# A change to a kernel

A Trainium2 kernel in raw Bass. Each change is traced through the code before it is run; then its result is given, and at the end why.

## The inputs

From the reference program:

~~~python
kernel_name = 'mk_adaln_d1_jaxref_r8_b07b06'
~~~

The reference program's inputs, by name, type and shape:

~~~text
L0_attn_x: float32 [4, 1024, 128]
L0_attn_A_log: float32 [128, 16]
L0_attn_B_param: float32 [128, 16]
L0_attn_C_param: float32 [128, 16]
L0_attn_log_dt: float32 [128]
L0_attn_in_w: float32 [256, 128]
L0_attn_in_b: float32 [256]
L0_attn_out_w: float32 [128, 128]
L0_attn_out_b: float32 [128]
L0_attn_ln_g: float32 [128]
L0_attn_ln_b: float32 [128]
L0_ffn_W_proj: float32 [128, 128]
L0_ffn_b_proj: float32 [128]
L0_ffn_W_gate: float32 [128, 8]
L0_ffn_W1: float32 [8, 128, 512]
L0_ffn_b1: float32 [8, 512]
L0_ffn_ln1_g: float32 [8, 512]
L0_ffn_ln1_b: float32 [8, 512]
L0_ffn_W2: float32 [8, 512, 128]
L0_ffn_b2: float32 [8, 128]
L0_ffn_ln_g: float32 [128]
L0_ffn_ln_b: float32 [128]
L0_c: float32 [4, 128]
L0_wmod: float32 [128, 768]
~~~

## The kernel

This version passes the check below. Parts that the changes do not touch are left out, as marked.

~~~python
import concourse.bass as bass
from concourse import mybir
from contextlib import ExitStack
FP32 = mybir.dt.float32
BF16 = mybir.dt.bfloat16
I32 = mybir.dt.int32
ALU = mybir.AluOpType
ACT = mybir.ActivationFunctionType
AX = mybir.AxisListType
P = 128
B, L, D = 4, 1024, 128
NS = 16
IC = L // P
NT = B * IC
HT = IC // 2
N = B * L
E, H = 8, 512
KC = H // P
CAPACITY = int(2.0 * N / E)
MAX_TILES = N // P + E - 1
QD = 32
JQ = P // QD
LN_EPS = 1e-5
LOG_LO = -18.420680743952367
PJ = D + E
RING = 3
AHEAD = 5
TRING = 6
class Steps:
    def __init__(self, eng, sem):
        self.eng, self.sem, self.base, self.n = eng, sem, 0, 0
    def mark(self, ins):
        ins.then_inc(self.sem, 1)
        self.n += 1
        return self.now()
    def now(self):
        return self.base + self.n
    def settle(self, upto=None):
        self.eng.wait_ge(self.sem, self.now() if upto is None else upto)
    def enter(self, i, per):
        self.start, self.per = self.base + self.n, per
        self.base, self.n = self.start + i * per, 0
    def leave(self, rounds):
        assert self.n == self.per, (self.n, self.per)
        self.base, self.n = self.start + rounds * self.per, 0
def adaln_program(nc, x, A_log, B_param, C_param, log_dt, in_w, in_b, out_w, out_b, ln_g, ln_b,
                  W_proj, b_proj, W_gate, W1, b1, ln1_g, ln1_b, W2, b2, f_ln_g, f_ln_b, c, wmod, out):
    k_pad = nc.dram_tensor("k_pad", [D, 2 * P], FP32, kind="Internal").ap()
    la_rows = nc.dram_tensor("la_rows", [D, NS], FP32, kind="Internal").ap()
    xf_rows = nc.dram_tensor("xf_rows", [N, D], FP32, kind="Internal").ap()
    y_rows = nc.dram_tensor("y_rows", [N, D], FP32, kind="Internal").ap()
    ctx = ExitStack()
    with ctx:
        def sb(name, shape, dt=FP32):
            return ctx.enter_context(nc.sbuf_tensor(name, shape, dt))
        def sem(name):
            return ctx.enter_context(nc.semaphore(name))
        X = sb("X", [P, B, IC, D])
        Hh = sb("Hh", [P, B, IC, D])
        U = sb("U", [P, IC, B, D])
        Z = sb("Z", [P, IC, B, D])
        BIG = sb("BIG", [P, TRING * 4 * JQ * P])
        T = BIG[:, :].rearrange("p (s g j r) -> p s g j r", s=TRING, g=4, j=JQ)
        W1s = BIG[:, 0:E * H].rearrange("p (e h) -> p e h", e=E)
        W2s = BIG[:, E * H:2 * E * H].rearrange("p (e k d) -> p e k d", e=E, k=KC)
        SBk = sb("SBk", [P, QD, JQ, IC * B])
        V = sb("V", [P, QD, P])
        Wst = sb("Wst", [P, (D + 1) * NS])
        XF = U[:, :, :, :].rearrange("p a b d -> p (a b) d")
        KN = SBk[:, 0:NS].rearrange("p g j m -> p g (j m)")
        NR = sb("NR", [P, IC, D])
        NTt = sb("NTt", [P, IC, P])
        YT2 = V[:, 0:IC, :]
        YS = sb("YS", [P, 2, 4, P])
        St = sb("St", [P, IC, QD, B])
        Stmp = sb("Stmp", [P, QD, B])
        MOD = sb("MOD", [P, B, 4, D])
        GT = YS[:, 0]
        GT2 = YS[:, 1]
        GL = sb("GL", [P, B, D])
        GLB = sb("GLB", [P, B, D])
# ... lines 82 to 86 left out
        AL = sb("AL", [P, NS])
        BP = sb("BP", [P, NS])
        CP = sb("CP", [P, NS])
        LD = sb("LD", [P, 1])
        EA = sb("EA", [P, NS])
        DT = sb("DT", [P, 1])
        LA32 = sb("LA32", [P, QD])
        CB32 = sb("CB32", [P, QD])
        LAT = sb("LAT", [P, QD])
        CBT = sb("CBT", [P, QD])
        AQ = sb("AQ", [P, QD])
        KP = sb("KP", [P, 2 * P])
# ... lines 99 to 117 left out
        WPG = sb("WPG", [P, PJ])
        WPB = sb("WPB", [P, B, PJ])
        row_in = sb("row_in", [3, 2 * D])
        row_out = sb("row_out", [3, D])
        row_pj = sb("row_pj", [3, PJ])
        row_pb = sb("row_pb", [3, B * PJ])
        part_in = sb("part_in", [3, 2 * D], BF16)
        part_out = sb("part_out", [3, D], BF16)
        part_pb = sb("part_pb", [3, B * PJ], BF16)
# ... lines 127 to 135 left out
        BR = BIG[0:3, 2 * E * H:2 * E * H + (E * H + E * D) // 2].bitcast(BF16)
# ... lines 137 to 146 left out
        LG = flat_w[:, 0:NT * E].rearrange("p (t e) -> p t e", e=E)
# ... lines 148 to 172 left out
        OR = flat_s[:, 0:NT * P // 2].bitcast(BF16).rearrange("p (t r) -> p t r", t=NT)
        OT = flat_s[:, NT * P // 2:NT * P // 2 + NT * 3 * MAX_TILES // 2].bitcast(BF16).rearrange(
# ... lines 175 to 185 left out
        NH = flat_v[:, 0:RING * H].rearrange("p (u h) -> p u h", u=RING)
        AT = flat_v[:, RING * H:2 * RING * H].rearrange("p (u k q) -> p u k q", u=RING, k=KC)
        XG = flat_v[:, 2 * RING * H:2 * RING * H + RING * D].rearrange("p (u d) -> p u d", u=RING)
        XT = flat_v[:, 2 * RING * H + RING * D:2 * RING * (H + D)].rearrange("p (u d) -> p u d", u=RING)
        FO = flat_w[:, NT * E:NT * E + RING * D].rearrange("p (u d) -> p u d", u=RING)
# ... lines 191 to 194 left out
        PS = ctx.enter_context(nc.psum_tensor("PS", [P, 8, 512], FP32))
# ... lines 196 to 218 left out
        s_aq = sem("chunk_decay_ready")
# ... lines 220 to 224 left out
        s_me = sem("modulation_copied")
# ... lines 226 to 228 left out
        s_wge = sem("router_weight_copied")
        s_r2 = sem("projection_bias_products")
        s_r2e = sem("projection_weights_ready")
        s_gl = sem("final_gates_ready")
        s_b3 = sem("bias_parts_ready")
# ... lines 234 to 237 left out
        s_vh = sem("modulated_variances_ready")
        s_rh = sem("modulated_rstds_ready")
        s_nb = sem("norm_shifts_ready")
        s_var1 = sem("hidden_variance_ready")
        s_rsd1 = sem("hidden_rstd_ready")
        s_n = sem("norm_rows_ready")
        s_tp = sem("rows_transposed")
        s_nt = sem("transposes_copied")
        s_uz = sem("in_products")
        s_uze = sem("in_products_used")
        s_sin = sem("chunk_inputs")
        s_st = sem("chunk_states_ready")
        s_sbd = sem("block_states_ready")
        s_in = sem("conv_inside_done")
        s_y = sem("conv_bank_done")
        s_ys = sem("conv_bank_copied")
        s_yt = sem("conv_bank_transposed")
        s_yz = sem("gated_bank_ready")
        s_tp2 = sem("gated_rows_transposed")
        s_nt2 = sem("gated_transposes_copied")
        s_op = sem("out_products")
        s_tp3 = sem("norm2_rows_transposed")
        s_nt3 = sem("norm2_transposes_copied")
        s_pj = sem("projections")
        s_pje = sem("projections_copied")
        s_xf = sem("projected_rows_in_dram")
        s_w12 = sem("expert_weights_loaded")
        s_yzr = sem("expert_rows_zeroed")
        s_m = sem("assignment_ready")
        s_cnt = sem("counts_ready")
# ... lines 268 to 273 left out
        s_g = [sem(f"rows_gathered{u}") for u in range(RING)]
        s_xp = sem("gathered_transposed")
        s_xt = sem("gathered_transpose_copied")
        s_h = sem("hidden_ready")
        s_nh = sem("hidden_normed")
        s_hp = sem("hidden_transposed")
        s_a = sem("gelu_ready")
        s_o = sem("expert_out")
        s_f = sem("expert_rows_ready")
        s_sc = [sem(f"rows_scattered{u}") for u in range(RING)]
        s_x1 = sem("x1_ready")
        s_x1b = sem("x1_shifted")
        s_yl = [sem(f"expert_rows_loaded{b}") for b in range(B)]
        s_res = sem("result_ready")
        s_out = sem("result_stored")
        s_dve = sem("dve_steps")
        s_pool = sem("pool_steps")
        def pb_product(b):
            return PS[0:3, 0, 0:PJ] if b == B - 1 else PS[0:3, 1, 64 + b * PJ:64 + b * PJ + PJ]
        def bc(ap, shape):
            return ap.to_broadcast(shape)
        block = ctx.enter_context(nc.Block())
        @block.sync
        def _(sp):
            with nc.allow_non_contiguous_dma("small vectors"):
                for dst, src in ((AL[:], A_log), (LD[:], log_dt.rearrange("(d a) -> d a", a=1)),
                                 (BP[:], B_param), (CP[:], C_param)):
                    sp.dma_start(dst, src).then_inc(s_ssm, 16)
                for b in range(B):
                    sp.dma_start(X[:, b], x[b].rearrange("(i p) d -> p i d", p=P)).then_inc(s_x if b else s_x0, 16)
                for dst, src in ((outw, out_w), (wpr[:], W_proj), (wgt[:], W_gate),
                                 (bpc[:], b_proj.rearrange("(d a) -> d a", a=1)),
                                 (lngc[:], ln_g.rearrange("(d a) -> d a", a=1)),
                                 (lnbc[:], ln_b.rearrange("(d a) -> d a", a=1)),
                                 (row_in[:], bass.AP(tensor=in_b.tensor, offset=0, ap=[[0, 3], [1, 2 * D]])),
                                 (row_out[:], bass.AP(tensor=out_b.tensor, offset=0, ap=[[0, 3], [1, D]])),
                                 (row_pj[:, 0:D], bass.AP(tensor=b_proj.tensor, offset=0, ap=[[0, 3], [1, D]]))):
                    sp.dma_start(dst, src).then_inc(s_w, 16)
            sp.wait_ge(s_la, 1)
            sp.dma_start(la_rows, LA32[:, 0:NS]).then_inc(s_ld, 16)
            sp.wait_ge(s_ld, 16)
            sp.dma_start(Wst[:, 0:D * NS],
                         bass.AP(tensor=la_rows.tensor, offset=0, ap=[[0, P], [1, D * NS]])).then_inc(s_lb, 16)
            sp.wait_ge(s_kp, 1)
            sp.dma_start(k_pad, KP[:]).then_inc(s_kd, 16)
            for dst, src in ((gb1[:, 0, :], ln1_g.rearrange("e (k p) -> (e k) p", p=P)),
                             (gb1[:, 1, :], ln1_b.rearrange("e (k p) -> (e k) p", p=P)),
                             (b1n[:], b1.rearrange("e (k p) -> (e k) p", p=P)), (b2n[:], b2)):
                sp.dma_start(dst, src).then_inc(s_e, 16)
            for m, src in enumerate((f_ln_g, f_ln_b)):
                sp.dma_start(lngb[:, m, :], bass.AP(tensor=src.tensor, offset=0, ap=[[0, P], [1, D]])
                             ).then_inc(s_bc, 16)
            def toeplitz(k):
                for j in range(JQ):
                    src = bass.AP(tensor=k_pad.tensor, offset=(QD * j + 4 * k) * 2 * P,
                                  ap=[[1, P], [2 * P, 4], [1, P]])
                    sp.dma_start(T[:, k % TRING, :, j, :], src).then_inc(s_t[k], 16)
            sp.wait_ge(s_kd, 16)
            for k in range(TRING):
                toeplitz(k)
            sp.wait_ge(s_sbz, 2 * B)
            sp.dma_start(y_rows.rearrange("(p t) d -> p (t d)", p=P),
                         SBk[:].rearrange("p g j m -> p (g j m)")).then_inc(s_yzr, 16)
            for k in range(TRING, 8):
                sp.wait_ge(s_in, k - TRING + 1)
                toeplitz(k)
            sp.wait_ge(s_y, 8)
            sp.dma_start(W1s, W1.rearrange("e d h -> d e h")).then_inc(s_w12, 16)
            sp.dma_start(W2s, W2.rearrange("e (k q) d -> q e k d", q=P)).then_inc(s_w12, 16)
            sp.wait_ge(s_b3, 2)
            for q in range(3):
                sp.dma_start(BR1[q:q + 1].rearrange("p e h -> p (e h)"), b1p[:, q, :]).then_inc(s_br, 16)
                sp.dma_start(BR2[q:q + 1].rearrange("p e d -> p (e d)"), b2p[:, q, :]).then_inc(s_br, 16)
            for b in range(B):
                sp.wait_ge(s_pje, 2 * b + 2)
                sp.dma_start(xf_rows[b * L:(b + 1) * L].rearrange("(i p) d -> p i d", p=P),
                             XF[:, b * IC:(b + 1) * IC, :]).then_inc(s_xf, 16)
            for u in range(RING):
                sp.wait_ge(s_sc[u], 16 * (MAX_TILES // RING))
            for b in range(B):
                sp.dma_start(U[:, b * 2:(b + 1) * 2].rearrange("p a b d -> p (a b) d"),
                             y_rows[b * L:(b + 1) * L].rearrange("(i p) d -> p i d", p=P)).then_inc(s_yl[b], 16)
            for b in range(B):
                sp.wait_ge(s_res, b + 1)
                sp.dma_start(out[b].rearrange("(i p) d -> p i d", p=P), Hh[:, b]).then_inc(s_out, 16)
            sp.wait_ge(s_out, 16 * B)
        @block.gpsimd
        def _(pool):
            g = nc.gpsimd
            step = Steps(pool, s_pool)
            def count_up(dst, n, base, per, channel):
                return g.iota(dst, pattern=[[per, n]], base=base, channel_multiplier=channel,
                              allow_small_or_imprecise_dtypes=True)
            step.mark(g.memset(ident[:], 0.0))
            step.mark(g.memset(onesb[:], 1.0))
            count_up(iota_d[:], P, P - 1, -1, 0)
            count_up(iota_d1[:], P, P, -1, 0)
            count_up(part[:], 1, 0, 0, 1)
# ... lines 372 to 377 left out
            g.memset(ones3[:], 1.0).then_inc(s_one, 1)
            pool.wait_ge(s_iota, 1)
            pool.wait_ge(s_one, 1)
            pool.wait_ge(s_la, 2)
            def v_exponents(c):
                n = QD // 4
                g.tensor_tensor(V[:, c * n:c * n + n, :], bc(iota_d1[:].unsqueeze(1), [P, n, P]),
                                bc(LAT[:, c * n:c * n + n].unsqueeze(2), [P, n, P]), ALU.mult).then_inc(s_vl, 1)
            def rstd(w, h, ready, done, count):
                pool.wait_ge(ready, count)
                g.tensor_tensor(rs[:, w, h, :], ve[:, w, h, :], half[:, 0:HT], ALU.pow).then_inc(done, 1)
            def zero_states(q):
                n = QD // (2 * B)
                g.memset(SBk[:, n * q:n * q + n].rearrange("p g j m -> p (g j m)"), 0.0).then_inc(s_sbz, 1)
            v_exponents(0)
            v_exponents(1)
# ... lines 394 to 396 left out
            v_exponents(3)
            pool.wait_ge(s_kp, 1)
            zero_states(0)
            def norm_step(q, h, clear):
                if clear:
                    pool.wait_ge(s_n, q - 2)
                rstd(1, 1 - h, s_vh, s_rh, q)
                rstd(0, 1 - h, s_vx, s_rx, q + 2)
                zero_states(q)
            for q in range(1, 2 * B - 1):
                norm_step(q, q % 2, q > 2)
            pool.wait_ge(s_n, 5)
            rstd(1, 0, s_vh, s_rh, 2 * B - 1)
            zero_states(2 * B - 1)
            pool.wait_ge(s_n, 6)
            rstd(1, 1, s_vh, s_rh, 2 * B)
            count_up(iota_b[:], P, 0, 1, 0)
# ... lines 414 to 422 left out
            g.affine_select(out=lower[:], in_=onesb[:], pattern=[[1, P]], compare_op=ALU.is_gt, fill=0.0,
                            base=0, channel_multiplier=-1).then_inc(s_one, 1)
            pool.wait_ge(s_gl, 1)
            for q in range(2 * B):
                pool.wait_ge(s_n, 2 * B + q - 1)
                rstd(1, q % 2, s_vh, s_rh, 2 * B + q + 1)
                b, t = q // 2, HT * (q % 2)
                g.tensor_tensor(Hh[:, b, t:t + HT], X[:, b, t:t + HT], bc(GLB[:, b:b + 1, :], [P, HT, D]),
                                ALU.add).then_inc(s_x1b, 1)
            pool.wait_ge(s_idx, 1)
            pool.wait_ge(s_xf, 16 * B)
            pool.wait_ge(s_yzr, 16)
            def gather(t):
                u = t % RING
                if t >= RING:
                    pool.wait_ge(s_xp, t - RING + 1)
                pool.indirect_dma_start(out=XG[:, u, :], out_offset=None, in_=xf_rows,
                                        in_offset=bass.IndirectOffsetOnAxis(ap=idgi[:, t:t + 1], axis=0),
                                        bounds_check=N - 1, oob_is_err=False).then_inc(s_g[u], 16)
            def scatter(t):
                pool.wait_ge(s_f, t + 1)
                pool.indirect_dma_start(out=y_rows, out_offset=bass.IndirectOffsetOnAxis(ap=idsi[:, t:t + 1], axis=0),
                                        in_=FO[:, t % RING, :], in_offset=None,
                                        bounds_check=N - 1, oob_is_err=False).then_inc(s_sc[t % RING], 16)
            for t in range(AHEAD):
                gather(t)
            for t in range(MAX_TILES + RING + 1):
                if t < MAX_TILES + RING:
                    pool.wait_ge(s_var1, t + 1)
                    g.tensor_tensor(rs1[:, t % RING, :], ve1[:, t % RING, :], half[:, 0:2],
                                    ALU.pow).then_inc(s_rsd1, 1)
                if t + AHEAD < MAX_TILES:
                    gather(t + AHEAD)
                if t > RING:
                    scatter(t - RING - 1)
        @block.scalar
        def _(act):
            a = nc.scalar
            with nc.allow_non_contiguous_dma("c transposed"):
                act.dma_start(cT[:], c.rearrange("b d -> d b")).then_inc(s_c, 16)
            act.dma_start(wm, wmod.rearrange("k (m d) -> k m d", m=6)).then_inc(s_wm, 16)
            act.dma_start(inw, in_w.rearrange("(a p) d -> p a d", p=P)).then_inc(s_w0, 16)
            act.wait_ge(s_ssm, 64)
            a.activation(EA[:], AL[:], ACT.Exp)
            a.activation(DT[:], LD[:], ACT.Exp).then_inc(s_ea, 1)
            act.wait_ge(s_c, 16)
            a.activation(scT[:], cT[:], ACT.Silu).then_inc(s_silu, 1)
            act.wait_ge(s_kl, 1)
            a.activation(KN, KN, ACT.Exp).then_inc(s_ke, 1)
            act.wait_ge(s_ptr, 1)
            a.copy(inwT[:], PS[:, 0, 0:2 * D])
            a.copy(outwT[:], PS[:, 0, 2 * D:3 * D])
            a.copy(wprT, PS[:, 0, 3 * D:4 * D]).then_inc(s_etr, 1)
            for b in range(B):
                act.wait_ge(s_mod, b + 1)
# ... lines 478 to 480 left out
            act.wait_ge(s_mod, B + 1)
            a.copy(MOD[:, :, 3, :], PS[:, 6, :].rearrange("p (b d) -> p b d", b=B)).then_inc(s_me, 1)
            a.activation(AQ[:], LAT[:], ACT.Exp, scale=float(P)).then_inc(s_aq, 1)
            act.wait_ge(s_lb, 16)
            a.activation(Wst[:, 0:D * NS], Wst[:, 0:D * NS], ACT.Exp,
# ... lines 486 to 488 left out
            def tiles(buf, b, h):
                return buf[:, bass.ds(b, 1), HT * h:HT * h + HT, :].rearrange("p a i d -> p (a i) d")
            def normed(src, b, h, before, turned, clear):
                q = 2 * b + h
                act.wait_ge(s_nb, before + q + 1)
                if clear:
                    act.wait_ge(turned, q - 1)
                for i in range(HT):
                    last = a.activation(NR[:, HT * h + i, :], tiles(src, b, h)[:, i, :], ACT.Identity,
                                        bias=nb[:, h, i:i + 1], scale=rs[:, 1, h, i:i + 1])
                last.then_inc(s_n, 1)
            def turned(b, h):
                act.wait_ge(s_tp, 2 * b + h + 1)
                a.copy(NTt[:, HT * h:HT * h + HT, :], PS[:, h, :]).then_inc(s_nt, 1)
            def split_uz(b, h):
                act.wait_ge(s_uz, 2 * b + h + 1)
                src = PS[:, 2 + 2 * h:4 + 2 * h, :].rearrange("p k (a c) -> p (k a) c", a=2)
                a.copy(U[:, HT * h:HT * h + HT, bass.ds(b, 1), :].rearrange("p i a d -> p (i a) d"), src[:, :, 0:D])
                a.activation(Z[:, HT * h:HT * h + HT, bass.ds(b, 1), :].rearrange("p i a d -> p (i a) d"),
                             src[:, :, D:2 * D], ACT.Silu).then_inc(s_uze, 1)
            act.wait_ge(s_r1, 1)
            normed(Hh, 0, 0, 0, s_tp, False)
            turned(0, 0)
            normed(Hh, 0, 1, 0, s_tp, False)
            split_uz(0, 0)
            turned(0, 1)
            with nc.scalar.Fori(1, B) as b:
                normed(Hh, b, 0, 0, s_tp, True)
                split_uz(b - 1, 1)
                turned(b, 0)
                normed(Hh, b, 1, 0, s_tp, True)
                split_uz(b, 0)
                turned(b, 1)
            split_uz(B - 1, 1)
            act.wait_ge(s_ptr, 2)
            a.copy(gb1T[:].rearrange("p m e k -> p (m e k)"), PS[:, 1, 0:2 * QD]).then_inc(s_etr, 1)
            act.wait_ge(s_st, 1)
            act.wait_ge(s_yzr, 16)
            for j in (2, 3):
                a.copy(SBk[QD * j:QD * j + QD, :, j, :].rearrange("p g (i b) -> p i g b", b=B),
                       St[QD * j:QD * j + QD]).then_inc(s_sbd, 1)
            for k in range(8):
                act.wait_ge(s_y, k + 1)
                if k >= 2:
                    act.wait_ge(s_yt, k - 1)
                dst = YS[:, k % 2, :, P - 1:P]
                dst = bass.AP(tensor=dst.tensor, offset=dst.offset, ap=[*dst.ap[:-1], [-1, P]])
                a.copy(dst, PS[:, k, :].rearrange("p (g q) -> p g q", g=4)).then_inc(s_ys, 1)
            def gated(q):
                h = q % 2
                act.wait_ge(s_tp2, q + 1)
                if q >= 2:
                    act.wait_ge(s_op, q - 1)
                a.copy(YT2[:, HT * h:HT * h + HT, :], PS[:, h, :]).then_inc(s_nt2, 1)
            def projected(q):
                act.wait_ge(s_pj, q + 1)
                src = PS[:, 6:8, :].rearrange("p k (a c) -> p (k a) c", a=2)
                a.copy(XF[:, HT * q:HT * q + HT, :], src[:, :, 0:D])
                a.copy(LG[:, HT * q:HT * q + HT, :], src[:, :, D:PJ]).then_inc(s_pje, 1)
            def turned2(q):
                h = q % 2
                act.wait_ge(s_tp3, q + 1)
                a.copy(NTt[:, HT * h:HT * h + HT, :], PS[:, 4 + h, :]).then_inc(s_nt3, 1)
            gated(0)
            for q in range(2 * B + 3):
# ... lines 554 to 563 left out
            def copy_xt(t, u, first):
                act.wait_ge(s_xp, t + 1)
                if not first:
                    act.wait_ge(s_h, t - RING + 1)
                a.copy(XT[:, u, :], PS[:, 4, 0:P]).then_inc(s_xt, 1)
            def gelu(t, u, first):
                e = act.value_load(texpi[0:1, bass.ds(t, 1)], min_val=0, max_val=E - 1)
                act.wait_ge(s_hp, t + 1)
                if not first:
                    act.wait_ge(s_o, t - RING + 1)
                for k in range(KC):
                    a.activation(AT[:, u, k, :], PS[:, 3, P * k:P * k + P], ACT.Gelu,
                                 bias=gb1T[:, 1, bass.ds(e, 1), k],
                                 scale=gb1T[:, 0, bass.ds(e, 1), k]).then_inc(s_a, 1)
# ... lines 578 to 590 left out
        def _(dve):
# ... lines 592 to 612 left out
            def tiles(buf, b, h):
                return buf[:, bass.ds(b, 1), HT * h:HT * h + HT, :].rearrange("p a i d -> p (a i) d")
            def row_stats(src, w, h):
                c = 4 * w + 2 * h
                v.memset(tick[:, c:c + 1], 0.0)
                for i in range(HT):
                    last = v.bn_stats(st[:, w, h, i, :], src[:, i, :])
                return last
            def row_means(w, h):
                c = 4 * w + 2 * h + 1
                v.memset(tick[:, c:c + 1], 0.0)
                for i in range(HT):
                    last = v.bn_aggr(mv[:, w, h, i, :], st[:, w, h, i, :])
                return last
            def row_vars(w, h):
                return v.tensor_scalar(ve[:, w, h, :], mv[:, w, h, :, 1], LN_EPS, None, ALU.add)
            def shifts(h):
                return v.scalar_tensor_tensor(nb[:, h, :], mv[:, 1, h, :, 0], -1.0, rs[:, 1, h, :],
                                              ALU.mult, ALU.mult)
            def modulate(b, h, first=False, last=False):
# ... lines 633 to 664 left out
                step.mark(row_stats(dst, 1, h))
            def three_parts(row, part_row, tmp):
                for m in range(2):
                    step.mark(v.tensor_copy(tmp, row))
                    step.settle()
                    step.mark(v.scalar_tensor_tensor(row, tmp, below[:, m:m + 1], row, ALU.mult, ALU.add))
                    step.settle()
                return v.tensor_copy(part_row, row)
# ... lines 673 to 682 left out
            step.settle()
            v.tensor_reduce(KP[:, 0:P], KN.rearrange("p n l -> p l n"), AX.X, ALU.add).then_inc(s_kp, 1)
            modulate(0, 0, first=True)
            dve.wait_ge(s_w, 144)
# ... lines 687 to 690 left out
            step.settle()
            three_parts(row_in[:], part_in[:], part_in[:]).then_inc(s_r1e, 1)
            dve.wait_ge(s_x, 16 * (B - 1))
            dve.wait_ge(s_me, B)
# ... lines 695 to 703 left out
            row_vars(1, 1).then_inc(s_vh, 1)
            dve.wait_ge(s_rh, 2 * B)
            shifts(1).then_inc(s_nb, 1)
            step.mark(v.tensor_copy(cbsT[:, 0, :], PS[:, 7, 256:260]))
            step.mark(v.tensor_scalar(cbsT[:, 1, :], PS[:, 7, 260:264], 1.0, None, ALU.add))
            step.mark(v.tensor_copy(WPG[:, 0:D], wpr[:]))
            step.mark(v.tensor_copy(WPG[:, D:PJ], PS[:, 7, 264:272]))
            step.mark(v.tensor_copy(row_pj[:, D:PJ], PS[0:3, 7, 272:280]))
            step.settle()
            for b in range(B):
                last = v.tensor_scalar(WPB[:, b, :], WPG[:], cbsT[:, 1, b:b + 1], None, ALU.mult)
            last.then_inc(s_wge, 1)
            dve.wait_ge(s_r2, 1)
            for b in range(B):
                last = v.tensor_tensor(row_pb[:, b * PJ:b * PJ + PJ], row_pj[:],
                                       pb_product(b), ALU.add)
            step.mark(last)
            step.settle()
            step.mark(three_parts(row_out[:], part_out[:], part_out[:]))
            three_parts(row_pb[:], part_pb[:], part_pb[:]).then_inc(s_r2e, 1)
            dve.wait_ge(s_me, B + 1)
            for m in (2, 3):
                step.mark(v.scalar_tensor_tensor(GT, MOD[:, :, m, :], -1.0, MOD[:, :, m, :], ALU.mult, ALU.max))
                step.mark(v.tensor_scalar(GT2, MOD[:, :, m, :], 0.0, 2.0, ALU.is_ge, ALU.mult))
                step.settle()
                step.mark(v.tensor_scalar(GT2, GT2, -1.0, None, ALU.add))
                step.mark(v.tensor_scalar(GT, GT, 0.25, None, ALU.max))
                step.settle()
                step.mark(v.tensor_tensor(MOD[:, :, m, :], GT, GT2, ALU.mult))
                step.settle()
            dve.wait_ge(s_bc, 32)
            v.tensor_tensor(GL[:], MOD[:, :, 3, :], bc(lngb[:, 0:1, :], [P, B, D]), ALU.mult)
            v.tensor_tensor(GLB[:], MOD[:, :, 3, :], bc(lngb[:, 1:2, :], [P, B, D]), ALU.mult).then_inc(s_gl, 1)
            dve.wait_ge(s_e, 64)
            for nat, rest, parts in ((b1n, b1r, b1p), (b2n, b2r, b2p)):
                step.mark(v.tensor_copy(parts[:, 0, :], nat[:]))
                step.settle()
                step.mark(v.tensor_tensor(rest[:], nat[:], parts[:, 0, :], ALU.subtract))
                step.settle()
                step.mark(v.tensor_copy(parts[:, 1, :], rest[:]))
                step.settle()
                step.mark(v.tensor_tensor(rest[:], rest[:], parts[:, 1, :], ALU.subtract))
                step.settle()
                v.tensor_copy(parts[:, 2, :], rest[:]).then_inc(s_b3, 1)
            step.mark(v.memset(St[:, 0], 0.0))
            dve.wait_ge(s_aq, 1)
            dve.wait_ge(s_sin, 2)
            sin = PS[:, 6:8, :].rearrange("p k (g i b) -> p i (k g) b", i=IC, b=B)
            step.settle()
            step.mark(v.tensor_copy(St[:, 1], sin[:, 0]))
            step.settle()
            for i in range(1, IC - 1):
                step.mark(v.tensor_tensor(Stmp[:], St[:, i], bc(AQ[:].unsqueeze(2), [P, QD, B]), ALU.mult))
                step.settle()
                last = v.tensor_tensor(St[:, i + 1], Stmp[:], sin[:, i], ALU.add)
                if i < IC - 2:
                    step.mark(last)
                    step.settle()
            step.mark(last)
            step.settle()
            v.tensor_tensor(St[:].rearrange("p i g b -> p g i b"), St[:].rearrange("p i g b -> p g i b"),
                            bc(CBT[:].unsqueeze(2).unsqueeze(3), [P, QD, IC, B]), ALU.mult).then_inc(s_st, 1)
            dve.wait_ge(s_st, 1)
            dve.wait_ge(s_yzr, 16)
            for j in (0, 1):
                v.tensor_copy(SBk[QD * j:QD * j + QD, :, j, :].rearrange("p g (i b) -> p i g b", b=B),
                              St[QD * j:QD * j + QD]).then_inc(s_sbd, 1)
            for k in range(8):
                dve.wait_ge(s_yt, k + 1)
                zk = Z[:].rearrange("p i b (j g) -> p g j (i b)", g=QD)[:, 4 * k:4 * k + 4]
                src = PS[:, k, :].rearrange("p (g j m) -> p g j m", g=4, j=JQ)
                for g4 in range(4):
                    last = v.tensor_tensor(zk[:, g4], src[:, g4], zk[:, g4], ALU.mult)
                last.then_inc(s_yz, 1)
            def mixer_out(b, h, first=False):
                q, o = 2 * b + h, 1 - h
                hb, xb = tiles(Hh, b, h), tiles(X, b, h)
                before = step.now()
                dve.wait_ge(s_op, q + 1)
                summed = step.mark(v.tensor_tensor(hb, PS[:, 2 + h, :].rearrange("p (i d) -> p i d", d=D), hb,
                                                   ALU.add))
                if not first:
                    step.settle(before)
                    means = step.mark(row_means(1, o))
                step.settle(summed)
                clipped = step.mark(v.tensor_scalar(hb, hb, 10.0, -10.0, ALU.min, ALU.max))
                if not first:
                    step.settle(means)
                    row_vars(1, o).then_inc(s_vh, 1)
                step.settle(clipped)
                gated = step.mark(v.tensor_tensor(hb, hb, bc(MOD[:, bass.ds(b, 1), 2, :], [P, HT, D]), ALU.mult))
                step.settle(gated)
                v.tensor_tensor(xb, xb, hb, ALU.add).then_inc(s_x1, 1)
                if not first:
                    dve.wait_ge(s_rh, 2 * B + q)
# ... lines 799 to 883 left out
            for c4 in range(4):
                v.tensor_tensor(OR[:, n * c4:n * c4 + n], bc(iota_b[:].unsqueeze(1), [P, n, P]),
                                bc(rowb[:, n * c4:n * c4 + n].unsqueeze(2), [P, n, P]), ALU.is_equal).then_inc(s_oh, 1)
                if c4 == 0:
                    dve.wait_ge(s_ot, 1)
# ... lines 889 to 902 left out
            def expert_step(t, u, rounds=None):
                static = isinstance(t, int)
                hidden, rows = not static or t < MAX_TILES, not static or RING <= t < MAX_TILES + RING
                stats = hidden or rows
                pairs = slice(0, 2) if hidden and rows else slice(0, 1) if hidden else slice(1, 2)
                if hidden:
                    dve.wait_ge(s_h, t + 1)
                    last = v.bn_stats(st1[:, u, 0, :], PS[:, u, :])
                if rows:
                    dve.wait_ge(s_o, t - RING + 1)
                    last = v.bn_stats(st1[:, u, 1, :], PS[:, 5 + u, 0:D])
                if stats:
                    step.mark(last)
                if not static or 1 <= t <= MAX_TILES:
                    dve.wait_ge(s_rsd1, t)
                    if not static or t > RING:
                        dve.wait_ge(s_hp, t - RING)
                    w = (u - 1) % RING
                    v.tensor_scalar(NH[:, w, :], PS[:, w, :], mv1[:, w, 0, 0:1], rs1[:, w, 0:1],
                                    ALU.subtract, ALU.mult).then_inc(s_nh, 1)
                if stats:
                    step.settle()
                    v.memset(tick[:, 0:1], 0.0)
                    for q in (0, 1)[pairs]:
                        last = v.bn_aggr(mv1[:, u, q, :], st1[:, u, q, :])
                    step.mark(last)
                if not static or t > RING:
                    w = (u - 1) % RING
                    dve.wait_ge(s_rsd1, t)
                    if rounds is not None:
                        dve.wait_ge(s_sc[w], 16 * rounds)
                    v.tensor_scalar(FO[:, w, :], PS[:, 5 + w, 0:D], mv1[:, w, 1, 0:1], rs1[:, w, 1:2],
                                    ALU.subtract, ALU.mult).then_inc(s_f, 1)
                if stats:
                    step.settle()
                    v.tensor_scalar(ve1[:, u, pairs], mv1[:, u, pairs, 1], LN_EPS, None, ALU.add).then_inc(s_var1, 1)
            step.mark(v.memset(ve1[:], 1.0))
            step.settle()
            def rounds_at(t):
                done = (t - RING - 1) // RING
                return done if done > 0 else None
            for t in range(3 * RING):
                expert_step(t, t % RING, rounds_at(t))
            with nc.vector.Fori(3, MAX_TILES // RING) as i:
                step.enter(i - 3, 2 * RING)
                for u in range(RING):
                    expert_step(RING * i + u, u, i - 1 if u else i - 2)
                step.leave(MAX_TILES // RING - 3)
            for t in range(MAX_TILES, MAX_TILES + RING + 1):
                expert_step(t, t % RING, rounds_at(t))
            dve.wait_ge(s_x1b, 2 * B)
            for b in range(B):
                yb = U[:, b * 2:(b + 1) * 2].rearrange("p a b d -> p (a b) d")
                dve.wait_ge(s_yl[b], 16)
                step.mark(v.tensor_tensor(yb, yb, bc(GL[:, b:b + 1, :], [P, IC, D]), ALU.mult))
                step.settle()
                v.tensor_tensor(Hh[:, b], Hh[:, b], yb, ALU.add).then_inc(s_res, 1)
        @block.tensor
        def _(pe):
            m = nc.tensor
            pe.wait_ge(s_id, 1)
            pe.wait_ge(s_w0, 16)
            m.transpose(PS[:, 0, 0:D], inw[:, 0, :], ident[:])
            m.transpose(PS[:, 0, D:2 * D], inw[:, 1, :], ident[:])
            pe.wait_ge(s_silu, 1)
            pe.wait_ge(s_wm, 16)
            wmf = wm.rearrange("p m d -> p (m d)")
            for b in range(B):
                m.matmul(PS[:, 2 + b, 0:3 * D], bc(scT[:, b:b + 1], [P, P]), wmf[:, 0:3 * D],
                         start=True, stop=True).then_inc(s_mod, 1)
                if b == 0:
# ... lines 974 to 976 left out
            for b in range(B):
                last = m.matmul(PS[:, 6, b * D:b * D + D], bc(scT[:, b:b + 1], [P, P]), wm[:, 5, :],
                                start=True, stop=True)
            last.then_inc(s_mod, 1)
# ... lines 981 to 984 left out
            m.matmul(PS[:, 7, 264:272], wprT, wgt[:], start=True, stop=True)
            m.matmul(PS[0:3, 7, 272:280], bc(bpc[:], [P, 3]), wgt[:], start=True, stop=True).then_inc(s_r1, 1)
            def rows_turn(h, q):
                pe.wait_ge(s_n, q + 1)
                for i in range(HT):
                    last = m.transpose(PS[:, h, P * i:P * i + P], NR[:, HT * h + i, :], ident[:])
                last.then_inc(s_tp, 1)
            def in_products(h, q, clear):
                pe.wait_ge(s_nt, q + 1)
                if clear:
                    pe.wait_ge(s_uze, q - 1)
                for i in range(HT):
                    dst = PS[:, 2 + 2 * h + i // 2, i % 2 * 256:i % 2 * 256 + 256]
                    m.matmul(dst, NTt[:, HT * h + i, :], inwG[:], start=True, stop=False)
                    last = m.matmul(dst, ones3[:], part_in[:], start=False, stop=True)
                last.then_inc(s_uz, 1)
# ... lines 1001 to 1016 left out
            for b in range(B):
                last = m.matmul(pb_product(b), bc(cbsT[:, 0, b:b + 1], [P, 3]), WPG[:], start=True, stop=True)
            last.then_inc(s_r2, 1)
            pe.wait_ge(s_uze, 2 * B)
            pe.wait_ge(s_wst, 1)
            pe.wait_ge(s_me, B + 1)
            Um = U[:].rearrange("p i b d -> p (i b) d")
            for g in range(QD):
                for j in range(JQ):
                    d = QD * j + g
                    last = m.matmul(PS[QD * j:QD * j + QD, 6 + g // 16, g % 16 * QD:g % 16 * QD + QD],
                                    Wst[:, d * NS:d * NS + QD], Um[:, :, d], start=True, stop=True,
                                    skip_group_check=True)
                if g % 16 == 15:
                    last.then_inc(s_sin, 1)
            pe.wait_ge(s_r2e, 1)
            def inside(k):
                pe.wait_ge(s_t[k], 16 * JQ)
                for g in range(4 * k, 4 * k + 4):
                    for j in range(JQ):
                        last = m.matmul(PS[QD * j:QD * j + QD, k, g % 4 * P:g % 4 * P + P], Um[:, :, QD * j + g],
                                 T[:, k % TRING, g % 4, j, :], start=(g % 4 == 0), stop=False, skip_group_check=True)
                last.then_inc(s_in, 1)
            def between(k):
                for g in range(4 * k, 4 * k + 4):
                    last = m.matmul(PS[:, k, g % 4 * P:g % 4 * P + P], SBk[:, g].rearrange("p j m -> p (j m)"),
                                    V[:, g, :], start=False, stop=True, skip_group_check=True)
                last.then_inc(s_y, 1)
            def back(k):
                pe.wait_ge(s_ys, k + 1)
                for g in range(4):
                    last = m.transpose(PS[:, k, P * g:P * g + P], YS[:, k % 2, g, :], ident[:])
                last.then_inc(s_yt, 1)
            for k in range(6):
                inside(k)
            pe.wait_ge(s_sbd, JQ)
            pe.wait_ge(s_v, 1)
            for k in range(8):
                if k >= 6:
                    inside(k)
                between(k)
                if k:
                    back(k - 1)
            back(7)
            def gated_turn(q):
                for i in range(HT):
                    last = m.transpose(PS[:, q % 2, P * i:P * i + P], Z[:, HT * (q % 2) + i, q // 2, :], ident[:])
                last.then_inc(s_tp2, 1)
            def gated_out(q):
                h = q % 2
                pe.wait_ge(s_nt2, q + 1)
                if q >= 2:
                    pe.wait_ge(s_x1, q - 1)
                for i in range(HT):
                    dst = PS[:, 2 + h, P * i:P * i + P]
                    m.matmul(dst, YT2[:, HT * h + i, :], outwT[:], start=True, stop=False)
                    last = m.matmul(dst, ones3[:], part_out[:], start=False, stop=True)
                last.then_inc(s_op, 1)
            def rows_turn2(q):
                pe.wait_ge(s_n, 2 * B + q + 1)
                for i in range(HT):
                    last = m.transpose(PS[:, 4 + q % 2, P * i:P * i + P], NR[:, HT * (q % 2) + i, :], ident[:])
                last.then_inc(s_tp3, 1)
            def project(q):
                b = q // 2
                pe.wait_ge(s_nt3, q + 1)
                if q:
                    pe.wait_ge(s_pje, q)
                for i in range(HT):
                    dst = PS[:, 6 + i // 2, i % 2 * 256:i % 2 * 256 + PJ]
                    m.matmul(dst, NTt[:, HT * (q % 2) + i, :], WPB[:, b, :], start=True, stop=False)
                    last = m.matmul(dst, ones3[:], part_pb[:, b * PJ:b * PJ + PJ], start=False, stop=True)
                last.then_inc(s_pj, 1)
# ... lines 1090 to 1112 left out
            def rows_in(t, u, rounds):
                pe.wait_ge(s_g[u], 16 * rounds)
                m.transpose(PS[:, 4, 0:P], XG[:, u, :], ident[:]).then_inc(s_xp, 1)
            def experts(i, name):
                regs = [pe.alloc_register(f"experts_{name}{q}") for q in range(2 * RING)]
                pe.load(regs, texpr[0:1, bass.ds(i, 1), 0:2 * RING].rearrange("p a c -> p (a c)"))
                return [pe.snap(r, donate=True, min_val=0, max_val=E - 1) for r in regs]
            def up(t, u, e):
                pe.wait_ge(s_xt, t + 1)
                m.matmul(PS[:, u, :], XT[:, u, :], W1s[:, bass.ds(e, 1), :].rearrange("p a h -> p (a h)"),
                         start=True, stop=False)
                m.matmul(PS[:, u, :], ones3[:], BR1[:, bass.ds(e, 1), :].rearrange("p a h -> p (a h)"),
                         start=False, stop=True).then_inc(s_h, 1)
            def turn(t, u):
                pe.wait_ge(s_nh, t + 1)
                for k in range(KC):
                    last = m.transpose(PS[:, 3, P * k:P * k + P], NH[:, u, P * k:P * k + P], ident[:])
                last.then_inc(s_hp, 1)
            def down(t, u, e, first):
                dst = PS[:, 5 + u, 0:D]
                if not first:
                    pe.wait_ge(s_f, t - RING + 1)
                for k in range(KC):
                    pe.wait_ge(s_a, KC * t + k + 1)
                    m.matmul(dst, AT[:, u, k, :], W2s[:, bass.ds(e, 1), k, :].rearrange("p a d -> p (a d)"),
                             start=(k == 0), stop=False)
                m.matmul(dst, ones3[:], BR2[:, bass.ds(e, 1), :].rearrange("p a d -> p (a d)"),
                         start=False, stop=True).then_inc(s_o, 1)
            def tile_step(t, u, i, e):
                static = isinstance(i, int)
                if not static or t + 2 < MAX_TILES:
                    up(t + 2, (u + 2) % RING, e[u + RING])
                if not static or t + RING < MAX_TILES:
                    rows_in(t + RING, u, i + 2)
                if not static or t >= 1:
                    down(t - 1, (u - 1) % RING, e[u], static and t - 1 < RING)
                turn(t, u)
# ... lines 1150 to 1174 left out
_INS = ['L0_attn_x', 'L0_attn_A_log', 'L0_attn_B_param', 'L0_attn_C_param', 'L0_attn_log_dt', 'L0_attn_in_w',
# ... lines 1176 to 1178 left out
_OUTS = [((4, 1024, 128), 'float32')]
def kernel(**inputs):
# ... lines 1181 to 1186 left out
    for name in _INS:
        a = _np.ascontiguousarray(inputs[name])
        arrays[f"in_{name}_dram"] = a
        args.append(nc.dram_tensor(f"in_{name}_dram", a.shape, _mybir.dt.from_np(a.dtype), kind="ExternalInput").ap())
    for i, (shape, dtype) in enumerate(_OUTS):
        dt = _mybir.dt.from_np(_np.dtype(dtype))
        args.append(nc.dram_tensor(f"out_{i}_dram", shape, dt, kind="ExternalOutput").ap())
# ... lines 1194 to 1198 left out
~~~

## The check

Each version is built for the chip and then run in the instruction-level simulator with its race detector on. The run must end, and the outputs must be finite and agree with the reference within bounds. A version can fail by a data race, a semaphore race, a deadlock, NaN or inf, wrong values, a read of memory that it has not written, or a refusal by the build. The simulator fills memory that was never written with NaN and refuses most reads of bytes that still belong to an earlier tile. The race detector takes semaphore waits and drains, with what follows from them, as order. Queue order serves between TensorE's matmuls and transposes, except in the row-tile case below; on another engine it does not order a compute instruction's write after an earlier compute instruction's read, whatever the distance. It also counts as data races, when nothing orders them, two engines on one PSUM bank and 32-partition quadrant, reads included; two matmuls from different row tiles of one tiling mode into one bank and quadrant; and two Pool instructions in which different Q7 cores both read or both write the same 16 partitions, the cores being counted from each operand's start partition. A wait on an engine's compute instruction covers its earlier compute instructions. Most reads of SBUF or PSUM bytes last written under another tensor's name are refused, padding included.

## Change 1, to the kernel above

~~~diff
--- before.py
+++ after.py
@@ -23,6 +23,7 @@
 LN_EPS = 1e-5
 LOG_LO = -18.420680743952367
 PJ = D + E
+POOL_UNITS = (1, 4)
 RING = 3
 AHEAD = 5
 TRING = 6
@@ -247,7 +248,7 @@
         s_uze = sem("in_products_used")
         s_sin = sem("chunk_inputs")
         s_st = sem("chunk_states_ready")
-        s_sbd = sem("block_states_ready")
+        s_sbd = [sem(f"block_states_ready{c2}") for c2 in range(2)]
         s_in = sem("conv_inside_done")
         s_y = sem("conv_bank_done")
         s_ys = sem("conv_bank_copied")
@@ -283,13 +284,16 @@
         s_sc = [sem(f"rows_scattered{u}") for u in range(RING)]
         s_x1 = sem("x1_ready")
         s_x1b = sem("x1_shifted")
-        s_yl = [sem(f"expert_rows_loaded{b}") for b in range(B)]
-        s_res = sem("result_ready")
+        s_yl = [sem(f"expert_rows_loaded{q}") for q in range(2 * B)]
+        s_fm = sem("pool_final_product")
+        s_res = [sem(f"result_ready{q}") for q in range(2 * B)]
         s_out = sem("result_stored")
         s_dve = sem("dve_steps")
         s_pool = sem("pool_steps")
         def pb_product(b):
             return PS[0:3, 0, 0:PJ] if b == B - 1 else PS[0:3, 1, 64 + b * PJ:64 + b * PJ + PJ]
+        def final_rows(q):
+            return U[:, q]
         def bc(ap, shape):
             return ap.to_broadcast(shape)
         block = ctx.enter_context(nc.Block())
@@ -350,13 +354,15 @@
                              XF[:, b * IC:(b + 1) * IC, :]).then_inc(s_xf, 16)
             for u in range(RING):
                 sp.wait_ge(s_sc[u], 16 * (MAX_TILES // RING))
-            for b in range(B):
-                sp.dma_start(U[:, b * 2:(b + 1) * 2].rearrange("p a b d -> p (a b) d"),
-                             y_rows[b * L:(b + 1) * L].rearrange("(i p) d -> p i d", p=P)).then_inc(s_yl[b], 16)
-            for b in range(B):
-                sp.wait_ge(s_res, b + 1)
-                sp.dma_start(out[b].rearrange("(i p) d -> p i d", p=P), Hh[:, b]).then_inc(s_out, 16)
-            sp.wait_ge(s_out, 16 * B)
+            for q in range(2 * B):
+                sp.dma_start(final_rows(q), y_rows[q * HT * P:(q + 1) * HT * P].rearrange("(i p) d -> p i d", p=P)
+                             ).then_inc(s_yl[q], 16)
+            for q in range(2 * B):
+                sp.wait_ge(s_res[q], 1)
+                b, i = q // 2, HT * (q % 2)
+                sp.dma_start(out[b, i * P:(i + HT) * P].rearrange("(i p) d -> p i d", p=P),
+                             Hh[:, b, i:i + HT]).then_inc(s_out, 16)
+            sp.wait_ge(s_out, 16 * 2 * B)
         @block.gpsimd
         def _(pool):
             g = nc.gpsimd
@@ -455,6 +461,13 @@
                     gather(t + AHEAD)
                 if t > RING:
                     scatter(t - RING - 1)
+            for n, q in enumerate(POOL_UNITS):
+                pool.wait_ge(s_yl[q], 16)
+                yb = final_rows(q)
+                g.tensor_tensor(yb, yb, bc(GL[:, q // 2:q // 2 + 1, :], [P, HT, D]), ALU.mult).then_inc(s_fm, 1)
+                pool.wait_ge(s_fm, n + 1)
+                hb = Hh[:, q // 2, HT * (q % 2):HT * (q % 2) + HT]
+                g.tensor_tensor(hb, hb, yb, ALU.add).then_inc(s_res[q], 1)
         @block.scalar
         def _(act):
             a = nc.scalar
@@ -522,11 +535,13 @@
             split_uz(B - 1, 1)
             act.wait_ge(s_ptr, 2)
             a.copy(gb1T[:].rearrange("p m e k -> p (m e k)"), PS[:, 1, 0:2 * QD]).then_inc(s_etr, 1)
-            act.wait_ge(s_st, 1)
             act.wait_ge(s_yzr, 16)
-            for j in (2, 3):
-                a.copy(SBk[QD * j:QD * j + QD, :, j, :].rearrange("p g (i b) -> p i g b", b=B),
-                       St[QD * j:QD * j + QD]).then_inc(s_sbd, 1)
+            for c2 in range(2):
+                act.wait_ge(s_st, c2 + 1)
+                half_g = slice(16 * c2, 16 * c2 + 16)
+                for j in (2, 3):
+                    a.copy(SBk[QD * j:QD * j + QD, half_g, j, :].rearrange("p g (i b) -> p i g b", b=B),
+                           St[QD * j:QD * j + QD, :, half_g]).then_inc(s_sbd[c2], 1)
             for k in range(8):
                 act.wait_ge(s_y, k + 1)
                 if k >= 2:
@@ -713,14 +728,6 @@
             for b in range(B):
                 last = v.tensor_scalar(WPB[:, b, :], WPG[:], cbsT[:, 1, b:b + 1], None, ALU.mult)
             last.then_inc(s_wge, 1)
-            dve.wait_ge(s_r2, 1)
-            for b in range(B):
-                last = v.tensor_tensor(row_pb[:, b * PJ:b * PJ + PJ], row_pj[:],
-                                       pb_product(b), ALU.add)
-            step.mark(last)
-            step.settle()
-            step.mark(three_parts(row_out[:], part_out[:], part_out[:]))
-            three_parts(row_pb[:], part_pb[:], part_pb[:]).then_inc(s_r2e, 1)
             dve.wait_ge(s_me, B + 1)
             for m in (2, 3):
                 step.mark(v.scalar_tensor_tensor(GT, MOD[:, :, m, :], -1.0, MOD[:, :, m, :], ALU.mult, ALU.max))
@@ -734,6 +741,37 @@
             dve.wait_ge(s_bc, 32)
             v.tensor_tensor(GL[:], MOD[:, :, 3, :], bc(lngb[:, 0:1, :], [P, B, D]), ALU.mult)
             v.tensor_tensor(GLB[:], MOD[:, :, 3, :], bc(lngb[:, 1:2, :], [P, B, D]), ALU.mult).then_inc(s_gl, 1)
+            dve.wait_ge(s_r2, 1)
+            for b in range(B):
+                last = v.tensor_tensor(row_pb[:, b * PJ:b * PJ + PJ], row_pj[:],
+                                       pb_product(b), ALU.add)
+            step.mark(last)
+            step.settle()
+            step.mark(three_parts(row_out[:], part_out[:], part_out[:]))
+            three_parts(row_pb[:], part_pb[:], part_pb[:]).then_inc(s_r2e, 1)
+            step.mark(v.memset(St[:, 0], 0.0))
+            dve.wait_ge(s_aq, 1)
+            for c2 in range(2):
+                dve.wait_ge(s_sin, c2 + 1)
+                half_g = slice(16 * c2, 16 * c2 + 16)
+                sin = PS[:, 6 + c2, :].rearrange("p (g i b) -> p i g b", i=IC, b=B)
+                S, decay, tmp = St[:, :, half_g], bc(AQ[:, half_g].unsqueeze(2), [P, 16, B]), Stmp[:, half_g]
+                step.mark(v.tensor_copy(S[:, 1], sin[:, 0]))
+                step.settle()
+                for i in range(1, IC - 1):
+                    step.mark(v.tensor_tensor(tmp, S[:, i], decay, ALU.mult))
+                    step.settle()
+                    step.mark(v.tensor_tensor(S[:, i + 1], tmp, sin[:, i], ALU.add))
+                    step.settle()
+                S = S.rearrange("p i g b -> p g i b")
+                v.tensor_tensor(S, S, bc(CBT[:, half_g].unsqueeze(2).unsqueeze(3), [P, 16, IC, B]),
+                                ALU.mult).then_inc(s_st, 1)
+                dve.wait_ge(s_st, c2 + 1)
+                if c2 == 0:
+                    dve.wait_ge(s_yzr, 16)
+                for j in (0, 1):
+                    v.tensor_copy(SBk[QD * j:QD * j + QD, half_g, j, :].rearrange("p g (i b) -> p i g b", b=B),
+                                  St[QD * j:QD * j + QD, :, half_g]).then_inc(s_sbd[c2], 1)
             dve.wait_ge(s_e, 64)
             for nat, rest, parts in ((b1n, b1r, b1p), (b2n, b2r, b2p)):
                 step.mark(v.tensor_copy(parts[:, 0, :], nat[:]))
@@ -745,29 +783,6 @@
                 step.mark(v.tensor_tensor(rest[:], rest[:], parts[:, 1, :], ALU.subtract))
                 step.settle()
                 v.tensor_copy(parts[:, 2, :], rest[:]).then_inc(s_b3, 1)
-            step.mark(v.memset(St[:, 0], 0.0))
-            dve.wait_ge(s_aq, 1)
-            dve.wait_ge(s_sin, 2)
-            sin = PS[:, 6:8, :].rearrange("p k (g i b) -> p i (k g) b", i=IC, b=B)
-            step.settle()
-            step.mark(v.tensor_copy(St[:, 1], sin[:, 0]))
-            step.settle()
-            for i in range(1, IC - 1):
-                step.mark(v.tensor_tensor(Stmp[:], St[:, i], bc(AQ[:].unsqueeze(2), [P, QD, B]), ALU.mult))
-                step.settle()
-                last = v.tensor_tensor(St[:, i + 1], Stmp[:], sin[:, i], ALU.add)
-                if i < IC - 2:
-                    step.mark(last)
-                    step.settle()
-            step.mark(last)
-            step.settle()
-            v.tensor_tensor(St[:].rearrange("p i g b -> p g i b"), St[:].rearrange("p i g b -> p g i b"),
-                            bc(CBT[:].unsqueeze(2).unsqueeze(3), [P, QD, IC, B]), ALU.mult).then_inc(s_st, 1)
-            dve.wait_ge(s_st, 1)
-            dve.wait_ge(s_yzr, 16)
-            for j in (0, 1):
-                v.tensor_copy(SBk[QD * j:QD * j + QD, :, j, :].rearrange("p g (i b) -> p i g b", b=B),
-                              St[QD * j:QD * j + QD]).then_inc(s_sbd, 1)
             for k in range(8):
                 dve.wait_ge(s_yt, k + 1)
                 zk = Z[:].rearrange("p i b (j g) -> p g j (i b)", g=QD)[:, 4 * k:4 * k + 4]
@@ -951,12 +966,14 @@
             for t in range(MAX_TILES, MAX_TILES + RING + 1):
                 expert_step(t, t % RING, rounds_at(t))
             dve.wait_ge(s_x1b, 2 * B)
-            for b in range(B):
-                yb = U[:, b * 2:(b + 1) * 2].rearrange("p a b d -> p (a b) d")
-                dve.wait_ge(s_yl[b], 16)
-                step.mark(v.tensor_tensor(yb, yb, bc(GL[:, b:b + 1, :], [P, IC, D]), ALU.mult))
+            last_units = [q for q in range(2 * B) if q not in POOL_UNITS]
+            for q in last_units:
+                dve.wait_ge(s_yl[q], 16)
+                yb = final_rows(q)
+                step.mark(v.tensor_tensor(yb, yb, bc(GL[:, q // 2:q // 2 + 1, :], [P, HT, D]), ALU.mult))
                 step.settle()
-                v.tensor_tensor(Hh[:, b], Hh[:, b], yb, ALU.add).then_inc(s_res, 1)
+                hb = Hh[:, q // 2, HT * (q % 2):HT * (q % 2) + HT]
+                v.tensor_tensor(hb, hb, yb, ALU.add).then_inc(s_res[q], 1)
         @block.tensor
         def _(pe):
             m = nc.tensor
@@ -1038,6 +1055,8 @@
                                  T[:, k % TRING, g % 4, j, :], start=(g % 4 == 0), stop=False, skip_group_check=True)
                 last.then_inc(s_in, 1)
             def between(k):
+                if k % 4 == 0:
+                    pe.wait_ge(s_sbd[k // 4], JQ)
                 for g in range(4 * k, 4 * k + 4):
                     last = m.matmul(PS[:, k, g % 4 * P:g % 4 * P + P], SBk[:, g].rearrange("p j m -> p (j m)"),
                                     V[:, g, :], start=False, stop=True, skip_group_check=True)
@@ -1049,7 +1068,6 @@
                 last.then_inc(s_yt, 1)
             for k in range(6):
                 inside(k)
-            pe.wait_ge(s_sbd, JQ)
             pe.wait_ge(s_v, 1)
             for k in range(8):
                 if k >= 6:
~~~

### Trace

1. Hunks in order.
- `POOL_UNITS = (1, 4)`: a constant naming two half-batch units.
- `s_sbd` becomes two semaphores. `s_yl` and `s_res` become lists of 8. `s_fm` is new, and `final_rows(q)` is `U[:, q]`.
- SP tail: 8 loads of 512 rows into `U[:, q]` and 8 stores from half of `Hh[:, b]`, with `s_out` up to 128.
- Pool tail: for units 1 and 4, `U[:, q] *= GL`, then `Hh += U[:, q]`.
- ACT: the `SBk` copies for j = 2, 3 are split by g halves.
- DVE: the projection-bias block moves after the gates. The state scan moves up and splits by PSUM bank 6 or 7. The expert-bias parts come later.
- DVE tail: six units instead of four batches.
- PE: the `s_sbd` wait moves into `between`, at k = 0 and k = 4.

2. Shapes of the final rows. `U` is `[P, IC, B, D]` = [128, 8, 4, 128], so `U[:, q]` is [128, 4, 128], and q in 0..7 covers IC = 8. The source `y_rows[q*512:(q+1)*512]` gives i = 4, p = 128, which matches. For q = 1 the target is b = 0, tiles 4..7, rows 512..1023, and `out[0, 512:1024]` agrees. For q = 4: b = 2, tiles 0..3, y rows 2048..2559, which is L*2. For q = 7: b = 3, tiles 4..7, rows 3584..4095. All eight units are covered once: Pool has {1, 4} and `last_units` is {0, 2, 3, 5, 6, 7}.

3. Can the loads overwrite `U` while XF still reads it? `XF` is a view of `U` and is read by SP's `s_xf` DMAs. SP itself does not wait on `s_xf`, but it waits on `s_sc[u]` at 16*13 for all three u (MAX_TILES = 32+8-1 = 39). The scatters follow Pool's `pool.wait_ge(s_xf, 16 * B)`. The reads are therefore complete, and the same `s_sc` waits order all scatters before the `y_rows` reads. Bytes are written and read under `U`.

4. Pool's first product, n = 0, q = 1. `pool.wait_ge(s_yl[1], 16)` is fed by exactly one DMA, so 16 means landed. GL is written by DVE just before GLB, whose instruction raises `s_gl`; Pool waited on `s_gl` earlier, and a wait on an engine's compute instruction covers its earlier compute instructions. The operands are SBUF fp32, and the broadcast has the form Pool already used for GLB. Then `s_fm` goes to 1 and Pool waits for 1 before reading `yb`. For n = 1 it reaches 2 and the wait is for 2. Only Pool raises `s_fm`.

5. Does Pool's `tensor_tensor(hb, hb, yb, ALU.add)` read `Hh` safely? The last writer is Pool's own `Hh = X + GLB`, raising `s_x1b`, and the Pool tail has no wait on `s_x1b`. By the check, queue order serves only between TensorE's matmuls and transposes, so it cannot be used here. Another chain is needed. The loop's `rs1` instruction on Pool raises `s_rsd1`. DVE does `dve.wait_ge(s_rsd1, t)` before the FO write that raises `s_f`, and Pool's `scatter` does `pool.wait_ge(s_f, t + 1)`. That `rs1` instruction is later on Pool than every `Hh` write, and a wait on it covers those. So Pool has returned knowledge of its own completed `Hh` writes. Other `Hh` users before this (DVE in `modulate` and `mixer_out`, ACT in `normed`) had to precede the `Hh = X + GLB` write or be ordered with it already; `mixer_out` is partly left out and unchanged. The suspicion closes on the `s_f` wait.

6. DVE tail against Pool tail. `dve.wait_ge(s_x1b, 2 * B)` stays before the loop. DVE and Pool touch different q of `U` and different halves of `Hh`; both only read GL. On DVE each product is marked and settled before its add. Pool operands all start at partition 0, so each core stays on its own 16 partitions.

7. SP stores. `s_res[q]` is raised once by whichever engine owns unit q, and SP waits for 1 on it. Separate semaphores mean no wait can be met by the wrong engine. The eight stores give 128, and the last wait is `16 * 2 * B` = 128. No cycle exists: Pool's tail needs `s_yl`, SP needs the scatters, and `scatter(38)` is issued at t = 42, inside the loop.

8. DVE's moved bias block. `s_r2` comes from PE after the `pb_product` matmuls, which depend on `s_wge`, raised before the moved point. The gates now precede it; they need `s_me` at B+1 (ACT, early) and `s_bc` (SP, no later dependence). `GT`/`GT2` live in `YS`, which ACT first writes after `s_y`, which follows `s_sbd[0]`, which follows these DVE steps. `row_pj` was settled before WPB. PE still waits on `s_r2e` before `inside(0)` writes bank 0, so the DVE reads of banks 0 and 1 precede it. Possible overlap with ACT's gb1T read of bank 1 hinges on PE's waits between the two writes, partly left out; `s_r2` itself is unchanged as the gate for DVE's read.

9. The scan, c2 = 0. `s_sin` ≥ 1 is raised at g = 15, after bank 6 is filled. DVE reads bank 6 while PE writes bank 7: different banks, no collision. `sin` is `PS[:, 6]` as (g 16, i 8, b 4), 512 columns, matching `g % 16 * QD`. The memset of `St[:, 0]` is no longer settled before the copy, but the copy writes `St[:, 1]`, and the following settle covers both before anything reads state 0. i runs 1..6: tmp from S[1] and AQ, settle, S[2], settle; at i = 6 S[7] is written and settled. The CBT product then reads S[0..7], all written. Its `s_st` reaches 1, and DVE waits for 1 before copying.

10. The scan, c2 = 1. `s_sin` ≥ 2 guards bank 7. `Stmp[:, 16:32]` and `St[:, :, 16:32]` are disjoint from what ACT reads of half 0. `s_st` reaches 2; ACT waits c2+1 = 2. Broadcast shapes [P, 16, B] and [P, 16, IC, B] match their operands.

11. `SBk` copies. `SBk[32j:32j+32, half_g, j, :]` viewed p i g b is [32, 8, 16, 4], equal to the `St` slice. ACT waits `s_yzr` before both halves, DVE in c2 = 0 before both. This orders the Pool zeros and SP's read of `SBk` ahead. Each `s_sbd[c2]` receives 2 from ACT and 2 from DVE, and JQ = 4 requires all. Had one semaphore been kept, a mixed count could pass early; the split avoids it.

12. PE. `between(0)` waits `s_sbd[0]` ≥ 4 and reads g 0..15 through k = 3; `between(4)` waits `s_sbd[1]` and reads g 16..31. Does `inside(6)` overwrite sin in bank 6 or 7 too early? It runs at k = 6, after `between(4)`, so DVE has finished both banks. `inside(0..5)` use banks 0..5. While PE runs `between(0..3)` and `back`, the other engines write only half-1 `SBk` bytes.

13. Waiting cycle through the scan? PE raises `s_sin` before waiting on `s_r2e`; DVE raises `s_r2e` before waiting on `s_sin`. ACT waits `s_yzr`, which needs the Pool zeros, and these need the norm steps, done earlier. The expert-bias parts now follow the scan; `s_b3` is used only by SP after `s_y` 8, and DVE reaches it without needing SP past `s_e`.

14. Step counts are taken at trace time, so moved marks shift every later wait consistently. Thirteen semaphores are added; the printed ones leave room.

15. No fault is found. The riskiest new access is Pool's in-place add into `Hh`, closed by the `rs1` → `s_rsd1` → `s_f` → `pool.wait_ge(s_f, t + 1)` chain; next is `inside(6)` over sin, closed by the wait in `between(4)`. The remaining risk lies in left-out lines. The forecast is a pass.

Verdict before the run: it passes the check (chance of passing: 88 in 100).

### Result

The version passed the check.

## Why change 1 passed

A near version failed with a data race:

~~~text
RaceCondition: Single-core race (core 0)
WRITE(YS) without proper synchronization with prior op WRITE(YS) which is DVE instruction #311, but this WRITE is only synchronized with DVE instructions through #308.
Prior Instruction I-2077 : DVE TensorScalarPtr wait:S[modulation_copied]>=5 out=[dt.float32@YS_set:[[1024, 128], [1, 512]]] in=[dt.float32@MOD_set+256:[[2048, 128], [512, 4], [1, 128]], -1, dt.float32@MOD_set+256:[[2048, 128], [512, 4], [1, 128]]] op0=AluOpType.mult reverse0=False op1=AluOpType.max reverse1=False apply_transpose=False is_tensor_scalar_addr=False is_scalar_tensor_tensor=True is_tensor_tensor_scan=False negate_second_output=False  update:S[dve_steps]++1
[cut]
~~~

From that version to this one:

~~~diff
--- before.py
+++ after.py
@@ -729,4 +729,17 @@
                 last = v.tensor_scalar(WPB[:, b, :], WPG[:], cbsT[:, 1, b:b + 1], None, ALU.mult)
             last.then_inc(s_wge, 1)
+            dve.wait_ge(s_me, B + 1)
+            for m in (2, 3):
+                step.mark(v.scalar_tensor_tensor(GT, MOD[:, :, m, :], -1.0, MOD[:, :, m, :], ALU.mult, ALU.max))
+                step.mark(v.tensor_scalar(GT2, MOD[:, :, m, :], 0.0, 2.0, ALU.is_ge, ALU.mult))
+                step.settle()
+                step.mark(v.tensor_scalar(GT2, GT2, -1.0, None, ALU.add))
+                step.mark(v.tensor_scalar(GT, GT, 0.25, None, ALU.max))
+                step.settle()
+                step.mark(v.tensor_tensor(MOD[:, :, m, :], GT, GT2, ALU.mult))
+                step.settle()
+            dve.wait_ge(s_bc, 32)
+            v.tensor_tensor(GL[:], MOD[:, :, 3, :], bc(lngb[:, 0:1, :], [P, B, D]), ALU.mult)
+            v.tensor_tensor(GLB[:], MOD[:, :, 3, :], bc(lngb[:, 1:2, :], [P, B, D]), ALU.mult).then_inc(s_gl, 1)
             dve.wait_ge(s_r2, 1)
             for b in range(B):
@@ -760,17 +773,4 @@
                     v.tensor_copy(SBk[QD * j:QD * j + QD, half_g, j, :].rearrange("p g (i b) -> p i g b", b=B),
                                   St[QD * j:QD * j + QD, :, half_g]).then_inc(s_sbd[c2], 1)
-            dve.wait_ge(s_me, B + 1)
-            for m in (2, 3):
-                step.mark(v.scalar_tensor_tensor(GT, MOD[:, :, m, :], -1.0, MOD[:, :, m, :], ALU.mult, ALU.max))
-                step.mark(v.tensor_scalar(GT2, MOD[:, :, m, :], 0.0, 2.0, ALU.is_ge, ALU.mult))
-                step.settle()
-                step.mark(v.tensor_scalar(GT2, GT2, -1.0, None, ALU.add))
-                step.mark(v.tensor_scalar(GT, GT, 0.25, None, ALU.max))
-                step.settle()
-                step.mark(v.tensor_tensor(MOD[:, :, m, :], GT, GT2, ALU.mult))
-                step.settle()
-            dve.wait_ge(s_bc, 32)
-            v.tensor_tensor(GL[:], MOD[:, :, 3, :], bc(lngb[:, 0:1, :], [P, B, D]), ALU.mult)
-            v.tensor_tensor(GLB[:], MOD[:, :, 3, :], bc(lngb[:, 1:2, :], [P, B, D]), ALU.mult).then_inc(s_gl, 1)
             dve.wait_ge(s_e, 64)
             for nat, rest, parts in ((b1n, b1r, b1p), (b2n, b2r, b2p)):
~~~

The most delicate spot is the shared buffer `YS`: `GT = YS[:, 0]` and `GT2 = YS[:, 1]` are gate scratch for DVE, while ACT later copies convolution banks into `YS[:, k % 2]`. ACT's copy waits on no semaphore that the gate block raises; of the printed waits only Pool's is on `s_gl`. In the passing version the gate loop ends in `step.settle()` ahead of the state scan. The DVE copies that end each half of the scan raise `s_sbd`, `between` waits on it (`pe.wait_ge(s_sbd[k // 4], JQ)`), it raises `s_y`, and ACT's copy waits `s_y`. So every ACT write follows the gates.

The near version ran the gates after the scan. Its `s_sbd` copies then came before the gates, so neither the chain through `s_y` nor ACT's own `act.wait_ge(s_st, c2 + 1)` covered DVE as far as the gates. The message shows this: the prior write is DVE #311 into `YS`, waiting `S[modulation_copied]>=5`, with input `MOD_set+256`, which is the `m = 2` write of `GT`. The later write is synchronized with DVE only through #308, which fits the half-1 product that raises `s_st` to 2, with the two `SBk` copies between it and #311. That later writer is cut from the message; likely it is ACT's `a.copy(dst, ...)`. The diff moves just that gate block back above `dve.wait_ge(s_r2, 1)`. The rule, from the check and the message: a write over bytes that another engine's compute instruction wrote earlier needs order behind it, such as a semaphore chain from that instruction or from a later compute instruction of the same engine.

On a chip. No chip run of this version is shown, and a pass in the simulator leaves that open.

The trace in hindsight. The forecast was right. Step 8 decided it: it named `GT`/`GT2` in `YS` and closed them through `s_sbd[0]` and `s_y`, the near version's broken chain, though step 15 ranked Pool's `Hh` add as riskier.

Step 12 is false in "the other engines write only half-1 `SBk` bytes": ACT also writes `YS`, and DVE writes `St` and `Stmp`. Step 13 is false in "without needing SP past `s_e`": the scan now precedes the bias parts and has `dve.wait_ge(s_yzr, 16)`, whose DMA SP issues after the `s_e` loads. No cycle follows, since SP's waits up to that DMA, the last on `s_sbz`, are met by work ahead of the scan.

Step 8's bank 1 doubt and step 5's `mixer_out` rested on left-out lines; the pass settles both for this checker only.

To carry over. When a change reorders blocks on one engine, check each scratch view of a shared buffer, such as `GT` in `YS`, for whether the other engine's later write is still ordered behind it by a semaphore raised after that scratch use.
